# Chunked mLSTM cross-attention block followed by a top-one routed expert MLP

A Trainium2 kernel in raw Bass, and a series of changes to it. Each change is traced through the code, then its result is given.

The kernel handles four batches of four 128-row chunks, so `NT` is 16, `CH` is 4 and `HN` is 8. An opening phase normalises each chunk of `x`, transposes it with the context on the tensor engine and forms the input and forget gates, whose running sums and maxima are taken in two halves. A loop of 16 steps then computes decayed attention scores, carried states, head normalisation, the residual, a second norm and router logits, each engine running its own stream with fixed step lags. Tokens are placed into expert slots, scattered to the DRAM buffer `xbuf` and passed through expert MLPs whose weights rotate through 11 slots of `W`. No order is automatic: every dependence between engines and DMAs is a counted semaphore, and buffers such as `xn`, `decay` and `ve` are reused modulo 4 or 5.

## The inputs

The reference program's inputs, by name, type and shape:

~~~text
x: float32 [4, 512, 256]
ctx_1024: float32 [4, 512, 256]
L0_xattn_igate_kernel: float32 [768, 8]
L0_xattn_igate_bias: float32 [8]
L0_xattn_fgate_kernel: float32 [768, 8]
L0_xattn_fgate_bias: float32 [8]
L0_ffn_w_router: float32 [256, 32]
L0_ffn_w_gate: float32 [32, 256, 256]
L0_ffn_w_up: float32 [32, 256, 256]
L0_ffn_w_down: float32 [32, 256, 256]
~~~

## The kernel

This version passes the check below. Parts that the changes do not touch are left out, as marked.

~~~python
from contextlib import ExitStack
import concourse.bass as bass
from concourse import mybir
ALU = mybir.AluOpType
ACT = mybir.ActivationFunctionType
F32 = mybir.dt.float32
BF16 = mybir.dt.bfloat16
I32 = mybir.dt.int32
U32 = mybir.dt.uint32
AX_X = mybir.AxisListType.X
P = 128
NEG = -1.0e30
LN_EPS = 1e-5
NORM_EPS = 1e-6
def build(nc, x, ctx_in, ik, ib, fk, fb, w_router, w_gate, w_up, w_down, consts, out):
    B, S, D = x.shape
    NH = ik.shape[1]
    HD = D // NH
    H1 = HD + 1
    CH = S // P
    NT = B * CH
    G = D // P
    HG = P // HD
    E = w_gate.shape[0]
    T = B * S
    C = -(-5 * T // (4 * E))
    SLOTS = E * C
    ROW = D + 4
    CW = 96
    HB = B // 2
    HN = NT // 2
    RH = HB * NH
    R = 32
    NSLOT = 11
    LAG = 5
    CHOSEN = LAG + CH + 1
    xbuf = nc.dram_tensor("xbuf", [SLOTS, ROW], F32).ap()
    x_t = x.rearrange("b (c p) d -> p (b c) d", p=P)
    ctx_t = ctx_in.rearrange("b (c p) d -> p (b c) d", p=P)
    out_rows = out.rearrange("b s d -> (b s) d")
    out_t = out.rearrange("b (c p) d -> p (b c) d", p=P)
    with ExitStack() as stack:
        def sb(name, shape, dt=F32):
            return stack.enter_context(nc.sbuf_tensor(name, shape, dt))
        def psum(name, shape, dt=F32):
            return stack.enter_context(nc.psum_tensor(name, shape, dt))
        def sem(name):
            return stack.enter_context(nc.semaphore(name))
        W = sb("W", [P, NSLOT, 3, G, D])
# ... lines 50 to 87 left out
        NC = consts.shape[1]
# ... lines 89 to 107 left out
        LATE = 5
        pool_f = qkT[:].rearrange("p a t -> p (a t)")
        NR = 16
        f = [0]
        def cut(n):
            f[0] += n
            return pool_f[:, f[0] - n:f[0]]
# ... lines 115 to 128 left out
        early = pearly[:, 0:NH * H1]
        def xtT_ps(n):
            return (pmisc if n <= NT - LAG else pq[:, n % 4])[:, 0:G * P]
        def log_ps(n):
            return (pmisc if n <= NT - LAG else pq[:, n % 4])[:, G * P:G * P + CW]
        cnt_ps = pmisc[:, 256 + CW:256 + CW + CH * E]
        x_in = [sem(f"x_in{b}") for b in range(B)]
        c_in = [sem(f"c_in{b}") for b in range(B)]
        cst_in, par_in, par_in2 = sem("cst_in"), sem("par_in"), sem("par_in2")
        w_in = [sem(f"w_in{s}") for s in range(NSLOT)]
        init_set, init_out = sem("init_set"), sem("init_out")
        cstb_set, ones_set = sem("cstb_set"), sem("ones_set")
        ln1_ready, xn_ready, tr1_ready, qk_copied = sem("ln1_ready"), sem("xn_ready"), sem("tr1_ready"), sem("qk_copied")
        rstd1_ready = sem("rstd1_ready")
# ... lines 143 to 176 left out
        def chunk(n):
            return slice(n * P, (n + 1) * P)
        PAIRS = NT // 2 - 1
        def first(u):
            return 2 * u if u <= PAIRS else PAIRS + u
        def chunks_of(u):
            return 2 if u < PAIRS else 1
        def unit_of(n):
            return n // 2 if n < 2 * PAIRS else n - PAIRS
        def halves(u):
            return slice(first(u) % 2, first(u) % 2 + chunks_of(u))
        def rows_of(u):
            return slice(first(u), first(u) + chunks_of(u))
        def sums_of(u):
            return slice(first(u) % 4, first(u) % 4 + chunks_of(u))
        def n_state(n):
            return (n // CH) * (CH - 1) + min(n % CH + 1, CH - 1)
        @block.sync
        def _(sp):
            for b in range(B):
                sp.dma_start(rowsX[:, b * CH:(b + 1) * CH, 0:D], x_t[:, b * CH:(b + 1) * CH, :]).then_inc(x_in[b], 16)
                if b == 0:
                    sp.dma_start(cst[:], consts).then_inc(cst_in, 16)
                sp.dma_start(ctxN[:, b * CH:(b + 1) * CH, :], ctx_t[:, b * CH:(b + 1) * CH, :]).then_inc(c_in[b], 16)
                if b == 0:
                    with nc.allow_non_contiguous_dma(reason="small parameters"):
                        for i, kern in enumerate((ik, fk)):
                            sp.dma_start(wg_in[:, :, i, :], kern.rearrange("(a p) h -> p a h", p=P)).then_inc(par_in, 16)
            with nc.allow_non_contiguous_dma(reason="small parameters"):
                sp.wait_ge(zeros_set, 1)
                sp.dma_start(wr[:, :, 0:E], w_router.rearrange("(g p) e -> p g e", p=P)).then_inc(par_in2, 16)
                for i, bb in enumerate((ib, fb)):
                    for r in range(B):
                        lo = (i * B + r) * NH
                        sp.dma_start(bias[lo:lo + NH, :], bb.rearrange("(h a) -> h a", a=1)).then_inc(par_in2, 16)
            def load_expert(e):
                s = e % NSLOT
                for m, w in enumerate((w_gate, w_up, w_down)):
                    sp.dma_start(W[:, s, m, :, :], w[e].rearrange("(p g) f -> p g f", g=G)).then_inc(w_in[s], 16)
            def store_base(n):
                sp.wait_ge(base_ready, n + 1)
                sp.dma_start(out_t[:, n, :], base[:, n % 2, :]).then_inc(base_out[n % 2], 16)
            def spread_queries(n):
                if n == 0:
                    sp.wait_ge(zeros_set, 2)
                sp.wait_ge(qk_copied, n + 1)
                if n >= 2:
                    sp.wait_ge(scores_done, n - 1)
                for h in range(HG):
                    r = slice(h * HD, (h + 1) * HD)
                    sp.dma_start(qm[r, n % 2, :, h, :], qT[r, :, chunk(n)]).then_inc(qm_in[n % 2], 16)
            spread_queries(0)
            spread_queries(1)
            def store_m(f):
                sp.wait_ge(m_ready, f + 1)
                for b in range(f * HB, (f + 1) * HB):
                    r = b % HB * NH
                    sp.dma_start(m_seq[32 * b:32 * b + 1].rearrange("p h c i -> p h (c i)"),
                                 neg_row[r:r + NH, :]).then_inc(m_in[b], 16)
            store_m(0)
            for n in range(2, NT):
                spread_queries(n)
                if n - 2 < NSLOT - LATE:
                    load_expert(n - 2)
                if n == 4:
                    sp.wait_ge(init_set, 2)
                    k = SLOTS // P
                    sp.dma_start(xbuf.rearrange("(p k) r -> p k r", k=k),
                                 xinit[:].unsqueeze(1).broadcast_to([P, k, ROW])).then_inc(init_out, 16)
                if n == 4:
                    store_m(1)
                if n >= 7:
                    store_base(n - 7)
            sp.wait_ge(mb_raw, NT)
            sp.wait_ge(exps_ready, 2)
            for e in range(NSLOT - LATE, NSLOT):
                load_expert(e)
            for n in range(NT - 7, NT):
                store_base(n)
            def load_rows(q):
                sp.dma_start(erow[0:C, 4 * q % NR:4 * q % NR + 4, :],
                             xbuf[4 * q * C:4 * (q + 1) * C, :].rearrange("(e c) r -> c e r", c=C)
                             ).then_inc(erow_in[q % 4], 16)
            sp.wait_ge(rows_out, 16 * NT)
            for q in range(NR // 4):
                load_rows(q)
            for e in range(E):
                if e % 4 == 3 and e // 4 + NR // 4 < E // 4:
                    for i in range(4):
                        sp.wait_ge(e_stored[i], 16 * (e // 4 + 1))
                    load_rows(e // 4 + NR // 4)
                if e + NSLOT < E:
                    sp.wait_ge(e_y, e + 1)
                    load_expert(e + NSLOT)
            for i in range(4):
                sp.wait_ge(e_stored[i], 16 * (E // 4))
        @block.gpsimd
        def _(pool):
            nc.gpsimd.memset(xinit[:], 0.0).then_inc(init_set, 1)
            pool.wait_ge(init_set, 1)
            nc.gpsimd.iota(xinit[:, D + 3:D + 4].bitcast(I32), pattern=[[0, 1]], base=T,
                           channel_multiplier=0).then_inc(init_set, 1)
            nc.gpsimd.iota(rowsX[:, :, D + 3].bitcast(I32), pattern=[[P, NT]], base=0,
                           channel_multiplier=1).then_inc(idset, 1)
            nc.gpsimd.memset(wr[:], 0.0).then_inc(zeros_set, 1)
            nc.gpsimd.memset(ve[:], 1.0).then_inc(ones_set, 1)
            nc.gpsimd.memset(qm[:], 0.0).then_inc(zeros_set, 1)
            pool.wait_ge(cst_in, 16)
            for b in range(B):
                pool.wait_ge(ln1_ready, b + 1)
                v = mv1[:, b * CH:(b + 1) * CH, 1]
                nc.gpsimd.tensor_tensor(v, v, neghalf[:, 0:CH], ALU.pow).then_inc(rstd1_ready, 1)
            def broadcast_m(n, s):
                b, c = divmod(n, CH)
                pool.wait_ge(m_in[b], 16)
                if n == 4:
                    pool.wait_ge(tr1_ready, NT)
                if n >= 5:
                    pool.wait_ge(own_done, n - 4)
                for signal, count in ((mb_ready, n),
                                      (r_ready, (s - 1) // 2), (rstd_ready, (s - 2) // 2)):
                    if count > 0:
                        pool.wait_ge(signal, count)
                v = decay[:, n % 5, :].rearrange("p (h i) -> p h i", i=P)
                nc.gpsimd.partition_broadcast(v, m_seq[32 * b:32 * b + 1, :, c, :], channels=P).then_inc(mb_raw, 1)
                pool.wait_ge(mb_raw, n + 1)
                nc.gpsimd.affine_select(out=v, in_=v, compare_op=ALU.is_ge, fill=NEG, base=0,
                                        pattern=[[0, NH], [1, P]], channel_multiplier=-1).then_inc(mb_ready, 1)
            pool.wait_ge(ones_set, 1)
            pool.wait_ge(zeros_set, 2)
            broadcast_m(0, 0)
            broadcast_m(1, 0)
            broadcast_m(2, 0)
            def scatter_rows(b):
                pool.wait_ge(slot_ready, b + 1)
                if b == 0:
                    pool.wait_ge(init_out, 16)
                    pool.wait_ge(idset, 1)
                for n in range(b * CH, (b + 1) * CH):
                    nc.gpsimd.indirect_dma_start(
# ... lines 317 to 319 left out
            def head_scale(u):
                pool.wait_ge(z_ready, u + 1)
                nc.gpsimd.tensor_tensor(small[:, 4 + u % 2, halves(u)].rearrange("p c h -> p (c h)"),
                                        small[:, 2 + u % 2, halves(u)].rearrange("p c h -> p (c h)"),
                                        neghalf[:, 0:NH * chunks_of(u)], ALU.pow).then_inc(r_ready, 1)
            def row_scale(u):
                pool.wait_ge(var_ready, u + 1)
                v = rowsX[:, rows_of(u), D + 1]
                nc.gpsimd.tensor_tensor(v, v, neghalf[:, 0:chunks_of(u)], ALU.pow).then_inc(rstd_ready, 1)
# ... lines 329 to 362 left out
        def _(act):
            def copy_qk(n):
                act.wait_ge(tr1_ready, n + 1)
                nc.scalar.copy(qkT[:, :, chunk(n)],
                               pq[:, n % 4, :].rearrange("p (a t) -> p a t", t=P)).then_inc(qk_copied, 1)
            def softplus_exp(f):
                act.wait_ge(gatesT_done, f + 1)
                if f == 0:
                    act.wait_ge(par_in2, 16 * (1 + 2 * B))
                else:
                    act.wait_ge(args_ready, 2)
                nc.scalar.activation(logf[0:R, :], row_bank[f][R:2 * R, :], ACT.Abs,
                                     bias=bias[R:2 * R, 0:1]).then_inc(act_gate, 1)
                act.wait_ge(act_gate, 2 * f + 1)
                nc.scalar.activation(logf[0:R, :], logf[0:R, :], ACT.Exp, scale=-1.0).then_inc(act_gate, 1)
            def softplus_ln(f):
                act.wait_ge(act_gate, 2 * f + 2)
                nc.scalar.activation(logf[0:R, :], logf[0:R, :], ACT.Ln, bias=1.0).then_inc(softplus_ready, 1)
            def exp_args(f):
                act.wait_ge(args_ready, 2 * f + 1)
                nc.scalar.activation(args[0:3 * R, :], args[0:3 * R, :], ACT.Exp).then_inc(exps_ready, 1)
            def copy_tok(f):
                act.wait_ge(tokT_done, f + 1)
                nc.scalar.copy(tok[:, f], tok_bank[f][:].rearrange("p (c r) -> p c r", c=CH)).then_inc(tok_ready, 1)
            for n in range(NT):
# ... lines 388 to 390 left out
                if n == HN + 2:
                    softplus_ln(0)
            exp_args(0)
            copy_tok(0)
            act.wait_ge(tok_ready, 1)
            def values(n):
                if n % CH == 0:
                    act.wait_ge(c_in[n // CH], 16)
                if n >= 4:
                    act.wait_ge(own_done, n - 3)
                    act.wait_ge(vp_ready, n_state(n - 4))
                nc.scalar.copy(ve[:, n % 4, 0:NH * H1].rearrange("p (h d) -> p h d", h=NH)[:, :, 0:HD],
                               ctxN[:, n, :].rearrange("p (h d) -> p h d", h=NH)).then_inc(ve_ready, 1)
            act.wait_ge(ones_set, 1)
            def decay_of(n):
                b, c = divmod(n, CH)
                if n == HN:
                    act.wait_ge(tok_ready, 2)
                f, r0 = n // HN, 3 * R + b % HB * NH
                act.wait_ge(mb_ready, n + 1)
                for h in range(NH):
                    v = decay[:, n % 5, h * P:(h + 1) * P]
                    last = nc.scalar.activation(v, v, ACT.Exp,
                                                bias=tok[:, f, c, r0 + h:r0 + h + 1])
                last.then_inc(exp_done, 1)
            def squares(u):
                act.wait_ge(hs_ready, first(u) + chunks_of(u))
                if 1 <= u <= PAIRS:
                    act.wait_ge(z_ready, u)
                nc.scalar.activation(sq[:, halves(u)], hs[:, sums_of(u), :, 0:HD], ACT.Square,
                                     scale=float(HD) ** -0.5).then_inc(sq_ready, 1)
            def norm_x1(n):
                act.wait_ge(coef_ready, unit_of(n) + 1)
                if n == 0:
                    act.wait_ge(chsel_ready, 2)
                if n >= 2:
                    act.wait_ge(xtT_done, n - 1)
                nc.scalar.activation(xt[:, n % 2, :], rowsX[:, n, 0:D], ACT.Identity, bias=bcoef[:, n, 1:2],
                                     scale=rowsX[:, n, D + 1:D + 2]).then_inc(xt_ready, 1)
            def copy_x1(n):
                act.wait_ge(xtT_done, n + 1)
                if n >= 2:
                    act.wait_ge(log_done, n - 1)
                nc.scalar.copy(xtT[:, n % 2], xtT_ps(n).rearrange("p (g t) -> p g t", g=G)).then_inc(xtT_ready, 1)
            def base_rows(n):
                act.wait_ge(coef_ready, unit_of(n) + 1)
                if n >= 2:
                    act.wait_ge(base_out[n % 2], 16 * (n // 2))
                nc.scalar.activation(base[:, n % 2, :], rowsX[:, n, 0:D], ACT.Identity,
                                     bias=bcoef[:, n, 1:2], scale=bcoef[:, n, 0:1]).then_inc(base_ready, 1)
            def copy_logits(n):
                act.wait_ge(log_done, n + 1)
                if n >= CH and n % CH == 0:
                    act.wait_ge(hot_ready, n // CH)
                nc.scalar.copy(logits[:, n % CH, :], log_ps(n)[:, 0:E]).then_inc(log_ready, 1)
            def exp_logits(b):
                act.wait_ge(lexp_in, b + 1)
                nc.scalar.activation(lwork[:, 1], lwork[:, 0], ACT.Exp).then_inc(lexp_ready, 1)
            values(0)
            values(1)
            decay_of(0)
            softplus_exp(1)
            for s in range(NT):
                if s + 1 < NT:
                    decay_of(s + 1)
                if s == 0:
                    softplus_ln(1)
                if s == 3:
                    exp_args(1)
                if s == 4:
                    copy_tok(1)
                if s + 2 < NT:
                    values(s + 2)
                if s >= LAG:
                    norm_x1(s - LAG)
                if s >= LAG + 1:
# ... lines 467 to 507 left out
        def _(pe):
            def gates(n):
                pe.wait_ge(qk_copied, n + 1)
                for i in range(2 * G):
                    o_ = gate_bank[n // HN][:, n % HN * 2 * NH:n % HN * 2 * NH + CW]
                    last = nc.tensor.matmul(o_, qkT[:, i, chunk(n)], wg[:, i, :],
                                            start=(i == 0), stop=(i == 2 * G - 1))
                last.then_inc(gates_done, 1)
            def gate_rows(f):
                pe.wait_ge(gates_copied, f + 1)
                for c in range(CH):
                    last = nc.tensor.transpose(row_bank[f][0:2 * R, chunk(c)],
                                               gsb[:, c].rearrange("p g r -> p (g r)"), ident)
                last.then_inc(gatesT_done, 1)
            def token_gates(f):
                pe.wait_ge(exps_ready, f + 1)
                pe.wait_ge(args_ready, 2 * f + 2)
                if f == 1:
                    pe.wait_ge(gatesT_copied, 2)
                for c in range(CH):
                    last = nc.tensor.transpose(tok_bank[f][:, chunk(c)], args[:, chunk(c)], ident)
                last.then_inc(tokT_done, 1)
            def state_decays(f):
                pe.wait_ge(chsel_ready, f + 1)
                if f == 0:
                    pe.wait_ge(gatesT_copied, 1)
                else:
                    pe.wait_ge(tok_ready, 2)
                nc.tensor.matmul(dec_bank[f][:, 0:2 * HB * G], headrow[R:2 * R, :],
                                 chsel[R:2 * R].rearrange("p g k -> p (g k)"), start=True,
                                 stop=True).then_inc(chdec_done, 1)
            pe.wait_ge(cst_in, 16)
            for n in range(NT):
                if n % CH == 0:
                    pe.wait_ge(c_in[n // CH], 16)
                pe.wait_ge(xn_ready, n + 1)
                if n >= 4:
                    pe.wait_ge(qk_copied, n - 3)
                for i in range(2 * G):
                    src = xn[:, n % 4, i * P:(i + 1) * P] if i < G else ctxN[:, n, (i - G) * P:(i - G + 1) * P]
                    last = nc.tensor.transpose(pq[:, n % 4, i * P:(i + 1) * P], src, ident)
                last.then_inc(tr1_ready, 1)
                if n == 1:
                    pe.wait_ge(wg_ready, 3)
                if n >= 1:
                    gates(n - 1)
                if n == HN + 1:
                    gate_rows(0)
            def scores(n):
                pe.wait_ge(qm_in[n % 2], 16 * HG * (n // 2 + 1))
                if n >= 2:
                    pe.wait_ge(c_ready, n - 1)
                for g in range(G):
                    last = nc.tensor.matmul(pq[:, 2 * (n % 2) + g, :], kT[:, g, chunk(n)],
                                            qm[:, n % 2, g].rearrange("p h i -> p (h i)"), start=True, stop=True)
                last.then_inc(scores_done, 1)
            scores(0)
            token_gates(0)
            state_decays(0)
            gates(NT - 1)
            gate_rows(1)
            def outputs(n):
                c = n % CH
                if c > 0:
                    pe.wait_ge(state_ready, n_state(n - 1))
                    if n == 1:
                        pe.wait_ge(chdec_ready, 1)
                    if n_state(n - 1) > 1:
                        pe.wait_ge(carried_ready, n_state(n - 1) - 1)
                    for g in range(G):
                        w = HG * H1
                        last = nc.tensor.matmul(early[:, g * w:(g + 1) * w], qT[:, g, chunk(n)],
                                                state[:, n_state(n - 1) % 2, g, :], start=True, stop=True)
                    last.then_inc(early_done, 1)
                pe.wait_ge(c_ready, n + 1)
                pe.wait_ge(ve_ready, n + 1)
                if n == 0:
                    pe.wait_ge(gates_copied, 1)
                else:
                    pe.wait_ge(hs_ready, n)
                for h in range(NH):
                    last = nc.tensor.matmul(pown[:, h * H1:h * H1 + CW], decay[:, n % 5, h * P:(h + 1) * P],
                                            ve[:, n % 4, h * H1:h * H1 + CW], start=True, stop=True)
                last.then_inc(own_done, 1)
# ... lines 592 to 604 left out
            def router(n):
                pe.wait_ge(xtT_ready, n + 1)
                if n == 0:
                    pe.wait_ge(par_in2, 16 * (1 + 2 * B))
                for g in range(G):
                    last = nc.tensor.matmul(log_ps(n), xtT[:, n % 2, g, :], wr[:, g, :], start=(g == 0),
                                            stop=(g == G - 1))
                last.then_inc(log_done, 1)
# ... lines 613 to 621 left out
            def transpose_x1(n):
                pe.wait_ge(xt_ready, n + 1)
                if n == 0:
                    pe.wait_ge(chdec_ready, 2)
                for g in range(G):
                    last = nc.tensor.transpose(xtT_ps(n)[:, g * P:(g + 1) * P], xt[:, n % 2, g * P:(g + 1) * P], ident)
                last.then_inc(xtT_done, 1)
            for s in range(NT):
# ... lines 630 to 637 left out
                if s >= 1:
                    outputs(s - 1)
                if s >= LAG:
                    if s > LAG:
                        pe.wait_ge(log_ready, s - LAG)
                    transpose_x1(s - LAG)
                if s == 3:
                    token_gates(1)
                if s == 4:
                    state_decays(1)
                if s >= CHOSEN and (s - CHOSEN) % CH == 0:
                    pe.wait_ge(xtT_ready, s - LAG + 1)
                    counts((s - CHOSEN) // CH)
            n = NT - LAG
            pe.wait_ge(cnt_read, B - 2)
# ... lines 653 to 670 left out
            def e_transpose(e):
                pe.wait_ge(e_xt, e + 1)
                if e >= 2:
                    pe.wait_ge(e_xtT, e - 1)
                bank = (pown, pearly)[e % 2]
                v = ext[0:C, e % 2, :].rearrange("c (p g) -> c g p", g=G)
                for g in range(G):
                    last = nc.tensor.transpose(bank[:, g * C:(g + 1) * C], v[:, g, :], ident[0:C, 0:C])
                last.then_inc(e_xtT_done, 1)
            def e_gate_up(e):
                s = e % NSLOT
                pe.wait_ge(w_in[s], 48 * (e // NSLOT + 1))
                pe.wait_ge(e_pad, 1)
                pe.wait_ge(e_xtT, e + 1)
# ... lines 685 to 693 left out
            def e_down(e):
                pe.wait_ge(e_h, e + 1)
                if e >= 2:
                    pe.wait_ge(e_out, e - 1)
                for j in range(G):
                    last = nc.tensor.matmul(pq[0:C, 2 + e % 2, 0:D], ehT[:, e % 2, j, :], W[:, e % NSLOT, 2, j, :],
                                            start=(j == 0), stop=(j == G - 1))
                last.then_inc(e_y, 1)
            pe.wait_ge(slot_ready, B)
            pe.wait_ge(fresh_ready, n_state(NT - 1))
            for _ in range(36):
                nc.tensor.matmul(pstate[:, 0:P], ident, ident, start=True, stop=True)
            e_transpose(0)
            for e in range(E):
                if e + 1 < E:
                    e_transpose(e + 1)
                e_gate_up(e)
# ... lines 711 to 714 left out
        def _(dve):
            V = nc.vector
            V.memset(wg[:], 0.0).then_inc(wg_ready, 1)
            V.memset(hotsum[:], 0.0).then_inc(cstb_set, 1)
            V.memset(gsb[:], 0.0).then_inc(cstb_set, 1)
            def norm_x(n):
                if n % CH == 0:
                    dve.wait_ge(rstd1_ready, n // CH + 1)
                if n >= 4:
                    dve.wait_ge(tr1_ready, n - 3)
                V.tensor_scalar(xn[:, n % 4, :], rowsX[:, n, 0:D], mv1[:, n, 0:1], mv1[:, n, 1:2],
                                ALU.subtract, ALU.mult).then_inc(xn_ready, 1)
            def stats_x(b):
                dve.wait_ge(x_in[b], 16)
                for n in range(b * CH, (b + 1) * CH):
                    V.bn_stats(st1[:, n, :], rowsX[:, n, 0:D]).then_inc(stats1_ready, 1)
                for n in range(b * CH, (b + 1) * CH):
                    dve.wait_ge(stats1_ready, n + 1)
                    V.bn_aggr(mv1[:, n, :], st1[:, n, :]).then_inc(aggr1_ready, 1)
                dve.wait_ge(aggr1_ready, (b + 1) * CH)
                v = mv1[:, b * CH:(b + 1) * CH, 1]
                V.tensor_scalar(v, v, LN_EPS, None, ALU.add).then_inc(ln1_ready, 1)
            gs = [0]
            def step(ins):
                gs[0] += 1
                ins.then_inc(gate_step, 1)
                dve.wait_ge(gate_step, gs[0])
            def copy_gates(f):
                dve.wait_ge(gates_done, (f + 1) * HN)
                if f == 0:
                    dve.wait_ge(cstb_set, 2)
                else:
                    dve.wait_ge(gatesT_done, 1)
                pgate = gate_bank[f][:, 0:HN * 2 * NH].rearrange("p (b c g h) -> p c g b h", b=HB, c=CH, g=2)
                for c in range(CH):
                    last = V.tensor_copy(gsb[:, c, :, 0:RH].rearrange("p g (b h) -> p g b h", b=HB), pgate[:, c])
                last.then_inc(gates_copied, 1)
            def add_bias(f):
                dve.wait_ge(act_gate, 2 * f + 1)
                dve.wait_ge(gatesT_done, f + 1)
                dve.wait_ge(par_in2, 16 * (1 + 2 * B))
                V.tensor_scalar(gates_sb[0:2 * R, :], row_bank[f][0:2 * R, :], bias[:, 0:1], None,
                                ALU.add).then_inc(gatesT_copied, 1)
                dve.wait_ge(gatesT_copied, f + 1)
                step(V.tensor_scalar(cumf[0:R, :], gates_sb[R:2 * R, :], 0.0, None, ALU.min))
            def sum_log_forget(f):
                dve.wait_ge(softplus_ready, f + 1)
                step(V.tensor_tensor(logf[0:R, :], cumf[0:R, :], logf[0:R, :], ALU.subtract))
                step(V.tensor_tensor_scan(cumf[0:R, :], one_col[0:R, :].broadcast_to([R, S]), logf[0:R, :], 0.0,
                                          ALU.mult, ALU.add))
            def running_max(f):
                step(V.tensor_tensor(a_row[0:R, :], gates_sb[0:R, :], cumf[0:R, :], ALU.subtract))
                step(V.tensor_tensor_scan(m_row[0:R, :], a_row[0:R, :], a_row[0:R, :], -3.0e38, ALU.max, ALU.max))
                if f == 1:
                    for b in range(HB):
                        dve.wait_ge(m_in[b], 16)
                V.tensor_scalar(neg_row[0:R, :], m_row[0:R, :], -1.0, None, ALU.mult).then_inc(m_ready, 1)
            A = args.rearrange("p (c i) -> p c i", c=CH)
            def exp_arguments(f):
                if f == 1:
                    dve.wait_ge(tokT_done, 1)
                mr = m_row[0:R, :].rearrange("p (c i) -> p c i", c=CH)
                ar = a_row[0:R, :].rearrange("p (c i) -> p c i", c=CH)
                ends = mr[:, :, P - 1:P].broadcast_to([R, CH, P])
                V.tensor_tensor(A[0:R], ar, ends, ALU.subtract)
                V.memset(A[R:2 * R, 0, :], 0.0)
                V.tensor_tensor(A[R:2 * R, 1:CH, :], mr[:, 0:CH - 1, P - 1:P].broadcast_to([R, CH - 1, P]),
                                mr[:, 1:CH, :], ALU.subtract)
                V.scalar_tensor_tensor(out=args[2 * R:3 * R, :], in0=cumf[0:R, :], scalar=-1.0, in1=m_row[0:R, :],
                                       op0=ALU.mult, op1=ALU.subtract).then_inc(args_ready, 1)
                V.tensor_copy(args[3 * R:4 * R, :], a_row[0:R, :]).then_inc(args_ready, 1)
            def select_decays(f):
                dve.wait_ge(exps_ready, f + 1)
                if f == 1:
                    dve.wait_ge(chdec_done, 1)
                V.tensor_tensor(chsel[R:2 * R], bgmask[R:2 * R, 0:HB * G].unsqueeze(2).broadcast_to([R, HB * G, 2]),
                                A[R:2 * R, 1:3, P - 1:P].rearrange("p a b -> p b a").broadcast_to([R, HB * G, 2]),
                                ALU.mult).then_inc(chsel_ready, 1)
            def copy_decays(f):
                dve.wait_ge(chdec_done, f + 1)
                V.tensor_copy(chdec[:, f * HB * G:(f + 1) * HB * G],
                              dec_bank[f][:, 0:2 * HB * G].rearrange("p (g k) -> p g k", k=2)).then_inc(chdec_ready, 1)
            stats_x(0)
            for n in range(CH):
                norm_x(n)
            dve.wait_ge(wg_ready, 1)
            dve.wait_ge(par_in, 16 * 2)
            wgs = wg[:, :, 0:2 * NH].rearrange("p a (i h) -> p a i h", i=2)
            V.tensor_copy(wgs[:, 0:G], wg_in[:, 0:G]).then_inc(wg_ready, 1)
            V.tensor_tensor(wgs[:, G:2 * G], wg_in[:, G:2 * G], wg_in[:, 2 * G:3 * G], ALU.add).then_inc(wg_ready, 1)
            dve.wait_ge(cst_in, 16)
            V.tensor_copy(cstb[:], tri_f).then_inc(cstb_set, 1)
            stats_x(1)
            for n in range(CH, 2 * CH):
                norm_x(n)
                if n == CH + 1:
                    stats_x(2)
            norm_x(HN)
            stats_x(3)
            norm_x(HN + 1)
            norm_x(HN + 2)
            norm_x(HN + 3)
            copy_gates(0)
            norm_x(HN + 4)
            add_bias(0)
            norm_x(HN + 5)
            sum_log_forget(0)
            norm_x(HN + 6)
            running_max(0)
            norm_x(HN + 7)
            exp_arguments(0)
            select_decays(0)
            copy_gates(1)
            copy_decays(0)
            dve.wait_ge(tok_ready, 1)
            dve.wait_ge(chdec_ready, 1)
            def decay_scores(n):
                dve.wait_ge(scores_done, n + 1)
                dve.wait_ge(exp_done, n + 1)
                V.scalar_tensor_tensor(out=decay[:, n % 5, :],
                                       in0=pq[:, 2 * (n % 2):2 * (n % 2) + 2, :].rearrange("p g i -> p (g i)"),
                                       scalar=float(HD) ** -0.5, in1=decay[:, n % 5, :],
                                       op0=ALU.mult, op1=ALU.mult).then_inc(c_ready, 1)
            def combine(n):
                b, c = divmod(n, CH)
                if n >= 4:
                    dve.wait_ge(norm_step, n // 2 - 1)
                ow = own.rearrange("p (h d) -> p h d", h=NH)
                if c > 0:
                    w = tok[:, b // HB, c, R + b % HB * NH:R + (b % HB + 1) * NH].unsqueeze(2).broadcast_to([P, NH, H1])
                    dve.wait_ge(early_done, n_state(n - 1))
                    V.tensor_tensor(carried[:], early.rearrange("p (h d) -> p h d", h=NH), w,
                                    ALU.mult).then_inc(carried_ready, 1)
                    dve.wait_ge(carried_ready, n_state(n - 1))
                    dve.wait_ge(own_done, n + 1)
                    V.tensor_tensor(hs[:, n % 4], ow, carried[:], ALU.add).then_inc(hs_ready, 1)
                else:
                    dve.wait_ge(own_done, n + 1)
                    V.tensor_copy(hs[:, n % 4], ow).then_inc(hs_ready, 1)
            def normalizer(u):
                b, c = divmod(first(u), CH)
                dve.wait_ge(hs_ready, first(u) + chunks_of(u))
                total = hs[:, sums_of(u), :, HD]
                n0, mean_sq = small[:, 0, halves(u)], small[:, 1, halves(u)]
                link(V.scalar_tensor_tensor(out=n0, in0=total, scalar=-1.0, in1=total, op0=ALU.mult, op1=ALU.max))
                link(V.tensor_tensor(n0, n0, tok[:, b // HB, c:c + chunks_of(u), 2 * R + b % HB * NH:2 * R + (b % HB + 1) * NH],
                                     ALU.max))
                link(V.tensor_scalar(n0, n0, NORM_EPS, None, ALU.add))
                link(V.tensor_tensor(n0, n0, n0, ALU.mult))
                dve.wait_ge(sq_ready, u + 1)
                link(V.tensor_reduce(mean_sq, sq[:, halves(u)], AX_X, ALU.add))
                if u >= 2:
                    dve.wait_ge(r_ready, u - 1)
                V.scalar_tensor_tensor(out=small[:, 2 + u % 2, halves(u)], in0=n0, scalar=1e-6, in1=mean_sq,
                                       op0=ALU.mult, op1=ALU.add).then_inc(z_ready, 1)
            links = [0]
            def link(ins):
                links[0] += 1
                ins.then_inc(route_step, 1)
                dve.wait_ge(route_step, links[0])
# ... lines 875 to 906 left out
            def residual(u):
# ... lines 908 to 913 left out
                x3 = rowsX[:, rows_of(u), 0:D].rearrange("p c (h d) -> p c h d", h=NH)
                V.tensor_tensor(x3, x3, hs[:, sums_of(u), :, 0:HD], ALU.add).then_inc(norm_step, 1)
                dve.wait_ge(norm_step, u + 1)
                ns = range(first(u), first(u) + chunks_of(u))
# ... lines 918 to 923 left out
                v = rowsX[:, rows_of(u), D + 1]
                V.tensor_scalar(v, v, LN_EPS, None, ALU.add).then_inc(var_ready, 1)
            def norm_coefs(u):
                dve.wait_ge(rstd_ready, u + 1)
                mean, rstd = (rowsX[:, rows_of(u), D + i] for i in range(2))
                V.tensor_scalar(bcoef[:, rows_of(u), 0], rstd, 1.0, None, ALU.add)
                V.scalar_tensor_tensor(out=bcoef[:, rows_of(u), 1], in0=mean, scalar=-1.0, in1=rstd,
                                       op0=ALU.mult, op1=ALU.mult).then_inc(coef_ready, 1)
            def choose(b):
                dve.wait_ge(log_ready, (b + 1) * CH)
                mx, fm = rsm[:, 0, :], rsm[:, 2, :]
                def wide(v):
                    return v.unsqueeze(2).broadcast_to([P, CH, E])
                link(V.tensor_reduce(mx, logits[:], AX_X, ALU.max))
                V.tensor_tensor(lwork[:, 0], logits[:], wide(mx), ALU.subtract).then_inc(lexp_in, 1)
                dve.wait_ge(lexp_in, b + 1)
                link(V.scalar_tensor_tensor(out=lwork[:, 2], in0=lwork[:, 0], scalar=0.0,
                                            in1=rev.unsqueeze(1).broadcast_to([P, CH, E]), op0=ALU.is_ge, op1=ALU.mult))
                link(V.tensor_reduce(fm, lwork[:, 2], AX_X, ALU.max))
                link(V.tensor_tensor(hot[:, b], lwork[:, 2], wide(fm), ALU.is_equal))
                V.engine_nop().then_inc(hot_ready, 1)
                V.tensor_scalar(rsm[:, 5, :], fm, -float(C), float(E * C), ALU.mult, ALU.add)
            def gate_of(b):
                g3 = rsm[:, 1, :]
                dve.wait_ge(lexp_ready, b + 1)
                link(V.tensor_reduce(g3, lwork[:, 1], AX_X, ALU.add))
                link(V.reciprocal(rowsX[:, b * CH:(b + 1) * CH, D + 2], g3))
            def place(b):
                pos, over, sl, first_slot = (rsm[:, i, :] for i in (3, 4, 6, 5))
                dve.wait_ge(cnt_done, b + 1)
                V.tensor_tensor(lwork[:, 3], cnt_ps.rearrange("p (t e) -> p t e", t=CH), hot[:, b],
                                ALU.mult).then_inc(cnt_read, 1)
                dve.wait_ge(cnt_read, b + 1)
                link(V.tensor_reduce(pos, lwork[:, 3], AX_X, ALU.add))
                V.tensor_tensor(sl, first_slot, pos, ALU.add)
                link(V.tensor_scalar(over, pos, float(C), float(2 * SLOTS), ALU.is_ge, ALU.mult))
                V.tensor_tensor(slot[:, b * CH:(b + 1) * CH], sl, over, ALU.add).then_inc(slot_ready, 1)
                if b + 1 < B:
                    with nc.allow_low_precision(reason="counts up to 16 are exact in bfloat16"):
                        link(V.tensor_reduce(hotpart[:], hot[:, b].rearrange("p t e -> p e t"), AX_X, ALU.add))
                    link(V.tensor_tensor(hotsum[:], hotsum[:], hotpart[:], ALU.add))
            dve.wait_ge(cstb_set, 3)
            scaled_values(0)
            for s in range(NT):
# ... lines 968 to 990 left out
                if s == 0:
                    add_bias(1)
                if s == 1:
                    sum_log_forget(1)
                if s == 2:
                    running_max(1)
                    exp_arguments(1)
                if s == 3:
                    select_decays(1)
                if s == 4:
                    copy_decays(1)
            combine(NT - 1)
            normalizer(PAIRS + 1)
            norm_coefs(PAIRS - 1)
            residual(PAIRS)
            residual(PAIRS + 1)
# ... lines 1007 to 1014 left out
            def e_norm(e):
# ... lines 1016 to 1021 left out
                V.tensor_scalar(ext[0:C, e % 2, :], r[:, 0:D], r[:, D:D + 1], r[:, D + 1:D + 2],
                                ALU.subtract, ALU.mult).then_inc(e_xt, 1)
            def e_evac(e):
                dve.wait_ge(e_xtT_done, e + 1)
                if e >= 2:
                    dve.wait_ge(e_gu, e - 1)
                V.tensor_copy(extT[:, e % 2, :, 0:C], (pown, pearly)[e % 2][:, 0:G * C].rearrange(
                    "p (g c) -> p g c", g=G)).then_inc(e_xtT, 1)
            def e_mul(e):
                dve.wait_ge(e_sil, e + 1)
                if e >= 2:
                    dve.wait_ge(e_y, e - 1)
                V.tensor_tensor(ehT[:, e % 2],
                                pq[:, e % 2, G * CW:2 * G * CW].rearrange("p (g c) -> p g c", g=G)[:, :, 0:C],
                                esil[:, e % 2], ALU.mult).then_inc(e_h, 1)
# ... lines 1037 to 1058 left out
_INS = ['x', 'ctx_1024', 'L0_xattn_igate_kernel', 'L0_xattn_igate_bias', 'L0_xattn_fgate_kernel',
        'L0_xattn_fgate_bias', 'L0_ffn_w_router', 'L0_ffn_w_gate', 'L0_ffn_w_up', 'L0_ffn_w_down']
def shape_constants(B, D, NH, E):
    import numpy as np
    HD = D // NH
    G, HG, H1 = D // P, P // HD, HD + 1
    R = B * NH
# ... lines 1066 to 1068 left out
    blockmask = np.tile((p[:, None] // HD == head[None, :]) * HD ** -0.5, (1, G))
# ... lines 1070 to 1072 left out
    rev = np.tile(E - np.arange(E), (P, 1))
# ... lines 1074 to 1076 left out
def kernel(**inputs):
# ... lines 1078 to 1083 left out
    for name in _INS:
        a = _np.ascontiguousarray(inputs[name])
        arrays[f"in_{name}_dram"] = a
        args.append(nc.dram_tensor(f"in_{name}_dram", a.shape, _mybir.dt.from_np(a.dtype), kind="ExternalInput").ap())
# ... lines 1088 to 1090 left out
    args.append(nc.dram_tensor("in_consts_dram", c.shape, _mybir.dt.from_np(c.dtype), kind="ExternalInput").ap())
    args.append(nc.dram_tensor("out_0_dram", (b, s, d), _mybir.dt.float32, kind="ExternalOutput").ap())
# ... lines 1093 to 1096 left out
~~~

## The check

Each version is built for the chip and then run in the instruction-level simulator with its race detector on. The run must end, and the outputs must be finite and agree with the reference within bounds. A version can fail by a data race (a PSUM bank conflict among them), a semaphore race, a deadlock, NaN or inf, wrong values, a read of memory that it has not written, or a refusal by the build. The simulator fills memory that was never written with NaN and refuses most reads of bytes that still belong to an earlier tile.

## Change 1, to the kernel above

This one passes the check and is taken as given; a later change starts from it.

~~~diff
--- before.py
+++ after.py
@@ -209,10 +209,16 @@
                     for r in range(B):
                         lo = (i * B + r) * NH
                         sp.dma_start(bias[lo:lo + NH, :], bb.rearrange("(h a) -> h a", a=1)).then_inc(par_in2, 16)
+            sp.wait_ge(init_set, 2)
+            k = SLOTS // P
+            sp.dma_start(xbuf.rearrange("(p k) r -> p k r", k=k),
+                         xinit[:].unsqueeze(1).broadcast_to([P, k, ROW])).then_inc(init_out, 16)
             def load_expert(e):
                 s = e % NSLOT
                 for m, w in enumerate((w_gate, w_up, w_down)):
                     sp.dma_start(W[:, s, m, :, :], w[e].rearrange("(p g) f -> p g f", g=G)).then_inc(w_in[s], 16)
+            for e in range(NSLOT - LATE):
+                load_expert(e)
             def store_base(n):
                 sp.wait_ge(base_ready, n + 1)
                 sp.dma_start(out_t[:, n, :], base[:, n % 2, :]).then_inc(base_out[n % 2], 16)
@@ -236,14 +242,7 @@
             store_m(0)
             for n in range(2, NT):
                 spread_queries(n)
-                if n - 2 < NSLOT - LATE:
-                    load_expert(n - 2)
-                if n == 4:
-                    sp.wait_ge(init_set, 2)
-                    k = SLOTS // P
-                    sp.dma_start(xbuf.rearrange("(p k) r -> p k r", k=k),
-                                 xinit[:].unsqueeze(1).broadcast_to([P, k, ROW])).then_inc(init_out, 16)
-                if n == 4:
+                if n == 5:
                     store_m(1)
                 if n >= 7:
                     store_base(n - 7)
@@ -455,9 +454,8 @@
                     decay_of(s + 1)
                 if s == 0:
                     softplus_ln(1)
-                if s == 3:
+                if s == 4:
                     exp_args(1)
-                if s == 4:
                     copy_tok(1)
                 if s + 2 < NT:
                     values(s + 2)
@@ -553,6 +551,7 @@
                     gates(n - 1)
                 if n == HN + 1:
                     gate_rows(0)
+            gates(NT - 1)
             def scores(n):
                 pe.wait_ge(qm_in[n % 2], 16 * HG * (n // 2 + 1))
                 if n >= 2:
@@ -564,7 +563,6 @@
             scores(0)
             token_gates(0)
             state_decays(0)
-            gates(NT - 1)
             gate_rows(1)
             def outputs(n):
                 c = n % CH
@@ -641,9 +639,8 @@
                     if s > LAG:
                         pe.wait_ge(log_ready, s - LAG)
                     transpose_x1(s - LAG)
-                if s == 3:
+                if s == 4:
                     token_gates(1)
-                if s == 4:
                     state_decays(1)
                 if s >= CHOSEN and (s - CHOSEN) % CH == 0:
                     pe.wait_ge(xtT_ready, s - LAG + 1)
@@ -701,7 +698,7 @@
                 last.then_inc(e_y, 1)
             pe.wait_ge(slot_ready, B)
             pe.wait_ge(fresh_ready, n_state(NT - 1))
-            for _ in range(36):
+            for _ in range(32):
                 nc.tensor.matmul(pstate[:, 0:P], ident, ident, start=True, stop=True)
             e_transpose(0)
             for e in range(E):
@@ -949,15 +946,16 @@
                 link(V.tensor_reduce(g3, lwork[:, 1], AX_X, ALU.add))
                 link(V.reciprocal(rowsX[:, b * CH:(b + 1) * CH, D + 2], g3))
             def place(b):
-                pos, over, sl, first_slot = (rsm[:, i, :] for i in (3, 4, 6, 5))
+                fm, pos, over, sl = (rsm[:, i, :] for i in range(2, 6))
                 dve.wait_ge(cnt_done, b + 1)
                 V.tensor_tensor(lwork[:, 3], cnt_ps.rearrange("p (t e) -> p t e", t=CH), hot[:, b],
                                 ALU.mult).then_inc(cnt_read, 1)
                 dve.wait_ge(cnt_read, b + 1)
                 link(V.tensor_reduce(pos, lwork[:, 3], AX_X, ALU.add))
-                V.tensor_tensor(sl, first_slot, pos, ALU.add)
                 link(V.tensor_scalar(over, pos, float(C), float(2 * SLOTS), ALU.is_ge, ALU.mult))
-                V.tensor_tensor(slot[:, b * CH:(b + 1) * CH], sl, over, ALU.add).then_inc(slot_ready, 1)
+                link(V.scalar_tensor_tensor(out=sl, in0=fm, scalar=-float(C), in1=pos, op0=ALU.mult, op1=ALU.add))
+                link(V.tensor_tensor(sl, sl, over, ALU.add))
+                V.tensor_scalar(slot[:, b * CH:(b + 1) * CH], sl, float(E * C), None, ALU.add).then_inc(slot_ready, 1)
                 if b + 1 < B:
                     with nc.allow_low_precision(reason="counts up to 16 are exact in bfloat16"):
                         link(V.tensor_reduce(hotpart[:], hot[:, b].rearrange("p t e -> p e t"), AX_X, ALU.add))
@@ -994,10 +992,10 @@
                     sum_log_forget(1)
                 if s == 2:
                     running_max(1)
+                if s == 3:
                     exp_arguments(1)
-                if s == 3:
+                if s == 4:
                     select_decays(1)
-                if s == 4:
                     copy_decays(1)
             combine(NT - 1)
             normalizer(PAIRS + 1)
~~~

## Change 2, on top of change 1

~~~diff
--- before.py
+++ after.py
@@ -809,17 +809,17 @@
             norm_x(HN)
             stats_x(3)
             norm_x(HN + 1)
+            copy_gates(0)
             norm_x(HN + 2)
+            add_bias(0)
             norm_x(HN + 3)
-            copy_gates(0)
+            sum_log_forget(0)
             norm_x(HN + 4)
-            add_bias(0)
             norm_x(HN + 5)
-            sum_log_forget(0)
+            running_max(0)
             norm_x(HN + 6)
-            running_max(0)
+            exp_arguments(0)
             norm_x(HN + 7)
-            exp_arguments(0)
             select_decays(0)
             copy_gates(1)
             copy_decays(0)
@@ -939,7 +939,6 @@
                 link(V.tensor_reduce(fm, lwork[:, 2], AX_X, ALU.max))
                 link(V.tensor_tensor(hot[:, b], lwork[:, 2], wide(fm), ALU.is_equal))
                 V.engine_nop().then_inc(hot_ready, 1)
-                V.tensor_scalar(rsm[:, 5, :], fm, -float(C), float(E * C), ALU.mult, ALU.add)
             def gate_of(b):
                 g3 = rsm[:, 1, :]
                 dve.wait_ge(lexp_ready, b + 1)
~~~

The change moves the first-half gate steps on the vector engine ahead among the `norm_x` calls and removes the write of `rsm[:, 5, :]` from `choose`. Two things are to be checked: whether the waits in `copy_gates(0)`, `add_bias(0)` and `sum_log_forget(0)` need only chunks whose `norm_x` is already issued, and whether `place` writes `rsm[:, 5, :]` before reading it.

`copy_gates(0)` now follows `norm_x(9)` and waits for `gates_done` 8. `gates(7)` runs in tensor trip 8, behind transposes that need `xn_ready` 9, given by `norm_x(8)`. `add_bias(0)` follows `norm_x(10)`. Its `gatesT_done` 1 comes from `gate_rows(0)` in trip 9, which needs chunk 9 and `gates_copied` 1, both already issued. Its `act_gate` 1 comes from `softplus_exp(0)`, which must precede `softplus_ln(0)` because that waits for `act_gate` 2. `softplus_ln(0)` stands in scalar trip `n == HN + 2`, which is 10; `copy_qk(10)` needs `tr1_ready` 11 and so `norm_x(10)`. `sum_log_forget(0)`, waiting for its `softplus_ready` 1, follows `norm_x(11)`. No wait needs a chunk beyond 10.

In the version it starts from, `place` unpacks `range(2, 6)`, so `sl` is `rsm[:, 5, :]`. Its first use there is `out=sl` of the linked `scalar_tensor_tensor`, computed from `fm` in row 2 and `pos` in row 3. The later reads of `sl` follow that completed write, so the value that `choose` put into row 5 was overwritten unread and its removal takes away no input.

Verdict: it passes the check.

Result: the version passed the check.

## Change 3, on top of change 2

~~~diff
--- before.py
+++ after.py
@@ -551,7 +551,6 @@
                     gates(n - 1)
                 if n == HN + 1:
                     gate_rows(0)
-            gates(NT - 1)
             def scores(n):
                 pe.wait_ge(qm_in[n % 2], 16 * HG * (n // 2 + 1))
                 if n >= 2:
~~~

The change removes the `gates(NT - 1)` call that stands on the tensor engine between the transpose loop and the definition of `scores`. Two things are to be checked: whether `gates_done` reaches the `2 * HN` for which `copy_gates(1)` waits, and whether the last chunk's columns of `gate_bank[1]` are written before `copy_gates(1)` reads them.

In the tensor loop `gates(n - 1)` runs for `n` = 1 to 15, which covers chunks 0 to 14, and each call adds 1 to `gates_done`. The removed line was the only remaining call for chunk 15. `copy_gates(1)` waits for `(f + 1) * HN`, which is 16, while the count ends at 15.

The vector engine stops there, ahead of `copy_decays(0)` and its whole step loop. The tensor engine passes `scores(0)`, `token_gates(0)` and `state_decays(0)`, then stops in `gate_rows(1)`, which needs `gates_copied` 2 from `copy_gates(1)`. The scalar engine stops in `softplus_exp(1)`, which needs `gatesT_done` 2 from `gate_rows(1)`. The sync engine stops in `spread_queries(3)`, which needs `scores_done` 2 when only `scores(0)` has run. No instruction is left that could supply the sixteenth count, so the run cannot end.

The columns of chunk 15 in `gate_bank[1]` are 112 to 127. `gates(14)` writes 96 columns from 96 on, so they hold products with the zero padding of `wg`, not gates. That second fault is never read, because the wait stops the copy first.

Verdict: it deadlocks.

Result: the version deadlocked.

~~~text
DeadlockException: Deadlock detected!
simulate(): machine quiescent with 13 timeline(s) still parked — deadlock:
  Core 0: DVE is stuck at I-2898 (EventSemaphore, just before kernel.py:746): gates_done (Sem131) is 15 and must be >= 16. Everything found on this core that adds to it has run; PE I-1557 (Matmult, kernel.py:511) is the last in program order.
  Core 0: SP is stuck at I-115 (DMACopy, kernel.py:233): scores_done (Sem156) is 1 and must be >= 2. PE I-1581 (Matmult, kernel.py:559) would add 1, but comes 8 instructions after I-1571, where PE is stuck; 14 more instructions would add to it.
[cut]
~~~

## Change 4, to the kernel above

This one passes the check and is taken as given; a later change starts from it.

~~~diff
--- before.py
+++ after.py
@@ -31,6 +31,8 @@
     HN = NT // 2
     RH = HB * NH
     R = 32
+    LOADS = [(0, 2), (2, CH)] + [(b * CH, (b + 1) * CH) for b in range(1, B)]
+    LOAD_AT = {a: i for i, (a, _) in enumerate(LOADS)}
     NSLOT = 11
     LAG = 5
     CHOSEN = LAG + CH + 1
@@ -132,8 +134,8 @@
         def log_ps(n):
             return (pmisc if n <= NT - LAG else pq[:, n % 4])[:, G * P:G * P + CW]
         cnt_ps = pmisc[:, 256 + CW:256 + CW + CH * E]
-        x_in = [sem(f"x_in{b}") for b in range(B)]
-        c_in = [sem(f"c_in{b}") for b in range(B)]
+        x_in = [sem(f"x_in{i}") for i in range(len(LOADS))]
+        c_in = [sem(f"c_in{i}") for i in range(len(LOADS))]
         cst_in, par_in, par_in2 = sem("cst_in"), sem("par_in"), sem("par_in2")
         w_in = [sem(f"w_in{s}") for s in range(NSLOT)]
         init_set, init_out = sem("init_set"), sem("init_out")
@@ -193,15 +195,15 @@
             return (n // CH) * (CH - 1) + min(n % CH + 1, CH - 1)
         @block.sync
         def _(sp):
-            for b in range(B):
-                sp.dma_start(rowsX[:, b * CH:(b + 1) * CH, 0:D], x_t[:, b * CH:(b + 1) * CH, :]).then_inc(x_in[b], 16)
-                if b == 0:
+            for i, (a, z) in enumerate(LOADS):
+                sp.dma_start(rowsX[:, a:z, 0:D], x_t[:, a:z, :]).then_inc(x_in[i], 16)
+                if i == 0:
                     sp.dma_start(cst[:], consts).then_inc(cst_in, 16)
-                sp.dma_start(ctxN[:, b * CH:(b + 1) * CH, :], ctx_t[:, b * CH:(b + 1) * CH, :]).then_inc(c_in[b], 16)
-                if b == 0:
+                sp.dma_start(ctxN[:, a:z, :], ctx_t[:, a:z, :]).then_inc(c_in[i], 16)
+                if i == 0:
                     with nc.allow_non_contiguous_dma(reason="small parameters"):
-                        for i, kern in enumerate((ik, fk)):
-                            sp.dma_start(wg_in[:, :, i, :], kern.rearrange("(a p) h -> p a h", p=P)).then_inc(par_in, 16)
+                        for k, kern in enumerate((ik, fk)):
+                            sp.dma_start(wg_in[:, :, k, :], kern.rearrange("(a p) h -> p a h", p=P)).then_inc(par_in, 16)
             with nc.allow_non_contiguous_dma(reason="small parameters"):
                 sp.wait_ge(zeros_set, 1)
                 sp.dma_start(wr[:, :, 0:E], w_router.rearrange("(g p) e -> p g e", p=P)).then_inc(par_in2, 16)
@@ -282,10 +284,10 @@
             nc.gpsimd.memset(ve[:], 1.0).then_inc(ones_set, 1)
             nc.gpsimd.memset(qm[:], 0.0).then_inc(zeros_set, 1)
             pool.wait_ge(cst_in, 16)
-            for b in range(B):
-                pool.wait_ge(ln1_ready, b + 1)
-                v = mv1[:, b * CH:(b + 1) * CH, 1]
-                nc.gpsimd.tensor_tensor(v, v, neghalf[:, 0:CH], ALU.pow).then_inc(rstd1_ready, 1)
+            for i, (a, z) in enumerate(LOADS):
+                pool.wait_ge(ln1_ready, i + 1)
+                v = mv1[:, a:z, 1]
+                nc.gpsimd.tensor_tensor(v, v, neghalf[:, 0:z - a], ALU.pow).then_inc(rstd1_ready, 1)
             def broadcast_m(n, s):
                 b, c = divmod(n, CH)
                 pool.wait_ge(m_in[b], 16)
@@ -538,8 +540,8 @@
                                  stop=True).then_inc(chdec_done, 1)
             pe.wait_ge(cst_in, 16)
             for n in range(NT):
-                if n % CH == 0:
-                    pe.wait_ge(c_in[n // CH], 16)
+                if n in LOAD_AT:
+                    pe.wait_ge(c_in[LOAD_AT[n]], 16)
                 pe.wait_ge(xn_ready, n + 1)
                 if n >= 4:
                     pe.wait_ge(qk_copied, n - 3)
@@ -701,7 +703,7 @@
                 last.then_inc(e_y, 1)
             pe.wait_ge(slot_ready, B)
             pe.wait_ge(fresh_ready, n_state(NT - 1))
-            for _ in range(36):
+            for _ in range(32):
                 nc.tensor.matmul(pstate[:, 0:P], ident, ident, start=True, stop=True)
             e_transpose(0)
             for e in range(E):
@@ -718,21 +720,22 @@
             V.memset(hotsum[:], 0.0).then_inc(cstb_set, 1)
             V.memset(gsb[:], 0.0).then_inc(cstb_set, 1)
             def norm_x(n):
-                if n % CH == 0:
-                    dve.wait_ge(rstd1_ready, n // CH + 1)
+                if n in LOAD_AT:
+                    dve.wait_ge(rstd1_ready, LOAD_AT[n] + 1)
                 if n >= 4:
                     dve.wait_ge(tr1_ready, n - 3)
                 V.tensor_scalar(xn[:, n % 4, :], rowsX[:, n, 0:D], mv1[:, n, 0:1], mv1[:, n, 1:2],
                                 ALU.subtract, ALU.mult).then_inc(xn_ready, 1)
-            def stats_x(b):
-                dve.wait_ge(x_in[b], 16)
-                for n in range(b * CH, (b + 1) * CH):
+            def stats_x(i):
+                a, z = LOADS[i]
+                dve.wait_ge(x_in[i], 16)
+                for n in range(a, z):
                     V.bn_stats(st1[:, n, :], rowsX[:, n, 0:D]).then_inc(stats1_ready, 1)
-                for n in range(b * CH, (b + 1) * CH):
+                for n in range(a, z):
                     dve.wait_ge(stats1_ready, n + 1)
                     V.bn_aggr(mv1[:, n, :], st1[:, n, :]).then_inc(aggr1_ready, 1)
-                dve.wait_ge(aggr1_ready, (b + 1) * CH)
-                v = mv1[:, b * CH:(b + 1) * CH, 1]
+                dve.wait_ge(aggr1_ready, z)
+                v = mv1[:, a:z, 1]
                 V.tensor_scalar(v, v, LN_EPS, None, ALU.add).then_inc(ln1_ready, 1)
             gs = [0]
             def step(ins):
@@ -795,8 +798,9 @@
                 V.tensor_copy(chdec[:, f * HB * G:(f + 1) * HB * G],
                               dec_bank[f][:, 0:2 * HB * G].rearrange("p (g k) -> p g k", k=2)).then_inc(chdec_ready, 1)
             stats_x(0)
-            for n in range(CH):
-                norm_x(n)
+            norm_x(0)
+            norm_x(1)
+            stats_x(1)
             dve.wait_ge(wg_ready, 1)
             dve.wait_ge(par_in, 16 * 2)
             wgs = wg[:, :, 0:2 * NH].rearrange("p a (i h) -> p a i h", i=2)
@@ -804,13 +808,15 @@
             V.tensor_tensor(wgs[:, G:2 * G], wg_in[:, G:2 * G], wg_in[:, 2 * G:3 * G], ALU.add).then_inc(wg_ready, 1)
             dve.wait_ge(cst_in, 16)
             V.tensor_copy(cstb[:], tri_f).then_inc(cstb_set, 1)
-            stats_x(1)
+            norm_x(2)
+            norm_x(3)
+            stats_x(2)
             for n in range(CH, 2 * CH):
                 norm_x(n)
                 if n == CH + 1:
-                    stats_x(2)
+                    stats_x(3)
             norm_x(HN)
-            stats_x(3)
+            stats_x(4)
             norm_x(HN + 1)
             norm_x(HN + 2)
             norm_x(HN + 3)
~~~

## Change 5, on top of change 4

This one passes the check and is taken as given; later changes start from it.

~~~diff
--- before.py
+++ after.py
@@ -396,8 +396,8 @@
             copy_tok(0)
             act.wait_ge(tok_ready, 1)
             def values(n):
-                if n % CH == 0:
-                    act.wait_ge(c_in[n // CH], 16)
+                if n in LOAD_AT:
+                    act.wait_ge(c_in[LOAD_AT[n]], 16)
                 if n >= 4:
                     act.wait_ge(own_done, n - 3)
                     act.wait_ge(vp_ready, n_state(n - 4))
~~~

## Change 6, on top of change 5

~~~diff
--- before.py
+++ after.py
@@ -798,9 +798,8 @@
                 V.tensor_copy(chdec[:, f * HB * G:(f + 1) * HB * G],
                               dec_bank[f][:, 0:2 * HB * G].rearrange("p (g k) -> p g k", k=2)).then_inc(chdec_ready, 1)
             stats_x(0)
-            norm_x(0)
-            norm_x(1)
-            stats_x(1)
+            for n in range(CH):
+                norm_x(n)
             dve.wait_ge(wg_ready, 1)
             dve.wait_ge(par_in, 16 * 2)
             wgs = wg[:, :, 0:2 * NH].rearrange("p a (i h) -> p a i h", i=2)
~~~

The change replaces `norm_x(0)`, `norm_x(1)` and `stats_x(1)` at the start of the vector stream with a loop of `norm_x` over the first `CH` chunks. Two things are to be checked: whether `rstd1_ready` can reach the count for which `norm_x(2)` waits, and whether each chunk is normalised once so that `xn_ready` at `n + 1` stands for chunk `n`.

After `stats_x(0)` the count `ln1_ready` is 1, and Pool's trip 0 brings `rstd1_ready` to 1, so `norm_x(0)` and `norm_x(1)` run. Chunk 2 is in `LOAD_AT` with value 1, so `norm_x(2)` waits for `rstd1_ready` 2. Only Pool's trip 1 supplies that, and it waits for `ln1_ready` 2. The call `stats_x(1)` is gone; the next call that raises `ln1_ready` is `stats_x(2)`, which stands behind `norm_x(2)` in the same vector stream. The circle is closed: the vector engine waits for Pool, and Pool waits for a vector instruction queued behind that wait.

The others stop in turn. The copy and the add that raise `wg_ready` to 3 are also behind `norm_x(2)`, so the tensor engine stops at `n` = 1, and the scalar engine finds no `tr1_ready` 3 for `copy_qk(2)`.

The loop is a second fault. `norm_x(2)` and `norm_x(3)` still stand behind `V.tensor_copy(cstb[:], tri_f)`, so chunks 2 and 3 would be normalised twice and `xn_ready` 5 would not stand for chunk 4. The deadlock comes first, at the first `norm_x(2)`.

Verdict: it deadlocks.

Result: the version deadlocked.

~~~text
DeadlockException: Deadlock detected!
simulate(): machine quiescent with 21 timeline(s) still parked — deadlock:
  core 0 I-1398: parked on SemWait { wait: SyncWait { sync_type: semaphore, id: 211, ant_name: Some("wg_ready"), wait_mode: sem_ge_imm, wait_value: Some(3), wait_reg: None }, receive_overhead_ns: 12 }
  core 0 I-2793: parked on SemWait { wait: SyncWait { sync_type: semaphore, id: 132, ant_name: Some("rstd1_ready"), wait_mode: sem_ge_imm, wait_value: Some(2), wait_reg: None }, receive_overhead_ns: 7 }
  core 0 I-2794: parked on DeviceAcquire { device: Engine { engine: DVE, component: WAIT_STAGE }, role: OTHER, parts: DeviceParts { mask: 65535, mode: 0 } }
  core 0 I-2796: parked on DeviceAcquire { device: Engine { engine: DVE, component: WAIT_STAGE }, role: OTHER, parts: DeviceParts { mask: 65535, mode: 0 } }
[cut]
~~~
